# A change to a kernel

A Trainium2 kernel in raw Bass. Each change is traced through the code before it is run; then its result is given, and at the end why.

## The inputs

From the reference program:

~~~python
kernel_name = 'mk_flamingo_gated_d1_seqx_r4_070a16'
~~~

The reference program's inputs, by name, type and shape:

~~~text
x: float32 [16, 112, 256]
ctx_1024: float32 [16, 375, 256]
mask_BxS2_if0: int32 [16, 375]
g_xattn: float32 [1]
g_ffn: float32 [1]
L0_xattn_Wq: float32 [256, 256]
L0_xattn_Wk: float32 [256, 256]
L0_xattn_Wv: float32 [256, 256]
L0_xattn_Wo: float32 [256, 256]
L0_xattn_bo: float32 [256]
L0_ffn_ln_w: float32 [256]
L0_ffn_ln_b: float32 [256]
L0_ffn_router_w: float32 [256, 8]
L0_ffn_gate_w: float32 [8, 256, 512]
L0_ffn_up_w: float32 [8, 256, 512]
L0_ffn_down_w: float32 [8, 512, 256]
L0_ffn_sh_gate: float32 [256, 512]
L0_ffn_sh_up: float32 [256, 512]
L0_ffn_sh_down: float32 [512, 256]
~~~

## The kernel

This version passes the check below. Parts that the changes do not touch are left out, as marked.

~~~python
from contextlib import ExitStack
import concourse.bass as bass
from concourse import mybir
F32 = mybir.dt.float32
BF16 = mybir.dt.bfloat16
I32 = mybir.dt.int32
U32 = mybir.dt.uint32
ALU = mybir.AluOpType
ACT = mybir.ActivationFunctionType
AX = mybir.AxisListType
B, S, D = 16, 112, 256
NK = 375
H, HD = 16, 16
E, FF = 8, 512
EPS = 1e-5
P = 128
T = B * S
KC = D // P
FC = FF // P
# ... lines 20 to 31 left out
G, GB = 4, 4
GT = GB * S
# ... lines 34 to 36 left out
def build(nc, x, ctx, g_xattn, g_ffn, Wq, Wk, Wv, Wo, bo, ln_w, ln_b, router_w, gate_w, up_w, down_w,
          sh_gate, sh_up, sh_down, out):
    stack = ExitStack()
    with stack:
        def sem(name):
            return stack.enter_context(nc.semaphore(name))
        def sb(name, shape, dt=F32, scope=stack):
            return scope.enter_context(nc.sbuf_tensor(name, shape, dt))
        def bank(name, n=1):
            return stack.enter_context(nc.psum_tensor(name, [P, n * 512], F32))
        def need(eng, s, count):
            if not (isinstance(count, int) and count <= 0):
                eng.wait_ge(s, count)
# ... lines 50 to 58 left out
        ed = sb("ed", [P, E, FC, D])
        sg = sb("sg", [P, KC, FF])
        su = sb("su", [P, KC, FF])
        sd = sb("sd", [P, FC, D])
        rw = sb("rw", [P, KC, E])
        lnw = sb("lnw", [S, D])
        lnb = sb("lnb", [S, D])
# ... lines 66 to 73 left out
        rstd2 = sb("rstd2", [S, B])
# ... lines 75 to 77 left out
        lower = sb("lower", [S, S])
        ones = sb("ones", [S, P])
        iota_e = sb("iota_e", [S, E])
        iota_t = sb("iota_t", [P, TILES])
        start_t = sb("start_t", [P, TILES])
        raw = ExitStack()
# ... lines 84 to 90 stand in the diff
        kp = sb("kp", [P, 2, PARTS, NK], BF16, scope=s1)
        kr = sb("kr", [P, 2, NK], scope=s1)
        vst = [sb(f"vst{p}", [P, 3, H, VW], scope=s1) for p in range(2)]
        wkT = sb("wkT", [P, KC, D], scope=s1)
# ... lines 95 to 106 left out
        pT = [sb(f"pT{hh}", [P, 3, HQ], scope=s1) for hh in range(2)]
        turned = sb("turned", [P, NB, 32], scope=s1)
        rec = sb("rec", [P, NB], scope=s1)
        scaled = sb("scaled", [P, NB, 32], scope=s1)
# ... lines 111 to 116 stand in the diff
        silu = [sb(f"silu{p}", [P, GT], scope=s2) for p in range(2)]
        hT = sb("hT", [P, FC, GT], scope=s2)
        lgT = sb("lgT", [E, GT], scope=s2)
        lg = sb("lg", [S, GB, E], scope=s2)
        top = sb("top", [S, GB], scope=s2)
        score = sb("score", [S, GB], scope=s2)
        eq = sb("eq", [S, GB, E], scope=s2)
        pick = sb("pick", [S, GB], scope=s2)
        hot = sb("hot", [S, B, E], scope=s2)
        before = sb("before", [S, B + 1, E], scope=s2)
        tot = sb("tot", [P, E], scope=s2)
        tot_i = sb("tot_i", [P, E], I32, scope=s2)
        ntile = sb("ntile", [P, E], scope=s2)
        upto = sb("upto", [P, E], scope=s2)
        first_row = sb("first_row", [P, E], scope=s2)
        passed = sb("passed", [P, TILES * E], scope=s2)
        texp = sb("texp", [P, TILES], scope=s2)
        texp_i = sb("texp_i", [P, TILES], I32, scope=s2)
        rank = sb("rank", [S, B, E], scope=s2)
        pos = sb("pos", [S, B], scope=s2)
        pos_i = sb("pos_i", [S, B], U32, scope=s2)
        xs = [sb(f"xs{p}", [P, XROW], scope=s2) for p in range(2)]
        who = [sb(f"who{p}", [P, 1], U32, scope=s2) for p in range(2)]
        xsT = sb("xsT", [P, KC, P], scope=s2)
        gact = sb("gact", [P, FF], scope=s2)
        hrow = sb("hrow", [P, FF], scope=s2)
        hrT = sb("hrT", [P, FC, P], scope=s2)
        resid = [sb(f"resid{p}", [P, D], scope=s2) for p in range(2)]
        orow = [sb(f"orow{p}", [P, D], scope=s2) for p in range(2)]
        s2.close()
        pair = bank("pair", 2)
        single = [bank(f"single{n}") for n in range(2, 8)]
        b0, b1 = pair[:, 0:512], pair[:, 512:1024]
        b2, b3, b4, b5, b6, b7 = (s[:, :] for s in single)
# ... lines 151 to 161 left out
        st_ok = sem("st_ok")
# ... lines 163 to 183 left out
        wo_done, x2_ok = sem("wo_done"), sem("x2_ok")
# ... lines 185 to 187 left out
        xft_done, xft_a, xft_v = sem("xft_done"), sem("xft_a"), sem("xft_v")
        lgT_done, lgT_ok, lg_done = sem("lgT_done"), sem("lgT_ok"), sem("lg_done")
        rt = sem("rt")
        tanh_top, score_ok, xe_ok = sem("tanh_top"), sem("score_ok"), sem("xe_ok")
        g_done, u_done, silu_ok, h_ok = sem("g_done"), sem("u_done"), sem("silu_ok"), sem("h_ok")
        dn_done, y_ok, resid_out = sem("dn_done"), sem("y_ok"), sem("resid_out")
        rank_done, rk = sem("rank_done"), sem("rk")
# ... lines 195 to 204 left out
        def stats(ve, first, cols=slice(0, B)):
            me, mo = st[:, cols, 1], st[:, cols, 4]
            ve_, vo = st[:, cols, 2], st[:, cols, 5]
            nc.vector.tensor_tensor(mean[:, cols], me, mo, ALU.add).then_inc(lnv, 1)
            nc.vector.tensor_tensor(tmp[:, cols], me, mo, ALU.subtract).then_inc(lnv, 1)
            nc.vector.tensor_tensor(var[:, cols], ve_, vo, ALU.add).then_inc(lnv, 1)
            ve.wait_ge(lnv, first + 3)
            nc.vector.tensor_scalar(mean[:, cols], mean[:, cols], 0.5, None, ALU.mult).then_inc(lnv, 1)
            nc.vector.tensor_tensor(tmp[:, cols], tmp[:, cols], tmp[:, cols], ALU.mult).then_inc(lnv, 1)
            nc.vector.tensor_scalar(var[:, cols], var[:, cols], 1.0 / D, None, ALU.mult).then_inc(lnv, 1)
            ve.wait_ge(lnv, first + 6)
            nc.vector.scalar_tensor_tensor(out=var[:, cols], in0=tmp[:, cols], scalar=0.25, in1=var[:, cols],
                                           op0=ALU.mult, op1=ALU.add).then_inc(lnv, 1)
        STATS_STEPS = 7
        block = stack.enter_context(nc.Block())
        def exists(b):
            return not isinstance(b, int) or b < B
        @block.sync
        def _(sp):
            def load_ctx(b, p):
                src = ctx[bass.ds(b, 1)]
# ... lines 226 to 241 left out
            for dst, src in ((bo_b, bo), (lnw, ln_w), (lnb, ln_b)):
                sp.dma_start(dst[:, :], src.rearrange("(a d) -> a d", a=1).broadcast_to([S, D])).then_inc(small_in, 16)
            for n, gate in enumerate((g_xattn, g_ffn)):
                sp.dma_start(gates[:, n:n + 1], gate.rearrange("(a d) -> a d", a=1).broadcast_to([P, 1])).then_inc(small_in, 16)
            def store_keys(b, o):
                sp.wait_ge(k3_ok, 2 * b + o + 1)
                sp.dma_start(k_dram[bass.ds(b, 1), o].rearrange("a t d e k -> (d e) (a t) k"), kp[:, o, :, :])\
                    .then_inc(k_out[o], 16)
            def load_stack(b, p, hh):
                need(sp, sc_done, 6 * b - 12 + 3 * hh + 3)
                sp.wait_ge(k_out[hh], 16 * b + 16)
                src = k_dram[bass.ds(b, 1), hh]
# ... lines 254 to 258 left out
                sp.dma_start(qst[p][0:ROWS, hh * HQ:(hh + 1) * HQ].rearrange("p (e q) -> p e q", q=S),
                             q_dram[hh, :, :, :, bass.ds(b * S, S)].rearrange("t d e q -> (t d) e q"))\
# ... lines 261 to 278 left out
            for p in range(2):
                for o in range(2):
                    sp.wait_ge(q_out[p][o], 16 * NPAIR * G // 2)
            sp.wait_ge(fill_ok, 3)
            with sp.Fori(0, TILES) as t:
                sp.dma_start(xs_dram[bass.ds(t * P, P), :], zrow[:, :]).then_inc(zero_out, 16)
# ... lines 285 to 292 left out
            def expert(e):
                for dst, w in ((eu, up_w), (ed, down_w)):
                    sp.dma_start(dst[:, bass.ds(e, 1), :, :],
                                 w[bass.ds(e, 1)].rearrange("e (k p) f -> p e k f", p=P)).then_inc(exp_in, 16)
# ... lines 297 to 306 left out
            for dst, w in ((sg, sh_gate), (su, sh_up), (sd, sh_down), (rw, router_w)):
                weight(dst[:, :, :], w).then_inc(sh_in, 16)
            sp.wait_ge(x2_ok, B)
            sp.wait_ge(zero_out, 16 * TILES)
            with sp.Fori(0, E) as e:
                sp.dma_start(eg[:, bass.ds(e, 1), :, :],
                             gate_w[bass.ds(e, 1)].rearrange("e (k p) f -> p e k f", p=P)).then_inc(exp_in, 16)
            out_rows = resid_dram.rearrange("(b s) d -> s b d", s=S)
            for g in range(G):
                sp.wait_ge(y_ok, 2 * g + 2)
                sp.dma_start(out_rows[:, GB * g:GB * g + GB, :], xall[:, GB * g:GB * g + GB, :]).then_inc(resid_out, 16)
            def load_rows(t, p):
                need(sp, xst_done, t - 1)
                need(sp, who_ok, t - 1)
                sp.dma_start(xs[p][:, :], xs_dram[bass.ds(t * P, P), :]).then_inc(xs_in[p], 16)
# ... lines 322 to 329 left out
        def _(pe):
            def tr(out_, in_, n):
                return nc.tensor.transpose(out_, in_, ident[0:n, 0:n])
            pe.wait_ge(ident_ok, 1)
            def turn_weight(n, out_bank):
                for k in range(KC):
                    for o in range(KC):
                        mm = tr(out_bank[:, k * D + o * P:k * D + (o + 1) * P], wraw[:, n, o, k * P:(k + 1) * P], P)
                mm.then_inc(wT_done, 1)
            pe.wait_ge(wk_in, 16)
            turn_weight(0, b0)
            def turn_ctx(b, p, i, k):
# ... lines 342 to 344 left out
                for c, (k0, n) in enumerate(KEY_CHUNKS):
                    mm = tr((b4, b5)[k][:, k0:k0 + n], cin[p][0:n, c, k * P:(k + 1) * P], n)
                mm.then_inc(ct_done, 1)
            def project_k(b, p, o):
                pe.wait_ge(ct_a, b + 1)
                pe.wait_ge(ct_v, b + 1)
                need(pe, kr_ok, 2 * b - 2 + o + 1)
                for k in range(KC):
                    mm = nc.tensor.matmul((b4, b5)[o][:, 0:NK], wkT[:, k, o * P:(o + 1) * P], ctxT[p][:, k, 0:NK],
                                          start=(k == 0), stop=(k == KC - 1))
                mm.then_inc(kmm, 1)
            def project_v(b, p, chunks, keys):
                o = chunks[0] // 2
                need(pe, kr_ok, keys)
                for c in chunks:
                    k0, n = KEY_CHUNKS[c]
                    for k in range(KC):
                        mm = nc.tensor.matmul((b4, b5)[o][0:n, (c % 2) * D:(c % 2 + 1) * D],
                                              ctxT[p][:, k, k0:k0 + n], wvT[:, k, :],
                                              start=(k == 0), stop=(k == KC - 1))
                mm.then_inc(vmm, 1)
# ... lines 366 to 368 left out
            turn_weight(1, b1)
            pe.wait_ge(wT_ok, 1)
            for o in range(2):
                project_k(0, 0, o)
# ... lines 373 to 376 left out
            turn_weight(2, b2)
            pe.wait_ge(wox_ok, 1)
            for g in range(4):
                for o in range(KC):
# ... lines 381 to 388 stand in the diff
                    need(pe, (xt_a, xt_v)[k], g)
                    for i in range(GB):
                        mm = tr((b6, b7)[k][:, i * S:(i + 1) * S], xn[:, i, k * P:(k + 1) * P], S)
                    mm.then_inc(xt_done, 1)
            def project_q(g, o):
# ... lines 394 to 396 left out
                for k in range(KC):
                    mm = nc.tensor.matmul((b0, b1, b2, b3)[2 * (g % 2) + o][:, 0:GT], wqT[:, k, o * P:(o + 1) * P],
                                          xnT[g % 2][:, k, :], start=(k == 0), stop=(k == KC - 1))
                mm.then_inc(qmm, 1)
# ... lines 401 to 406 stand in the diff
                for o in range(2):
                    project_q(g, o)
            def max_scores(b, p, heads):
                for h in heads:
# ... lines 411 to 413 left out
                    nc.tensor.matmul((b2, b3)[h % 2][0:S, 0:NK], qst[p][0:ROWS, h * S:(h + 1) * S],
                                     kst[p][0:ROWS, h * NK:(h + 1) * NK], start=True, stop=True).then_inc(smax, 1)
            def turn_max(b, p, hh):
                pe.wait_ge(mp_ok, 2 * b + hh + 1)
                need(pe, mt_ok, 2 * b + hh)
                need(pe, x2_ok, b - 2 + hh)
                for h in range(HH):
                    hd = hh * HH + h
                    mm = nc.tensor.transpose(b7.bitcast(BF16)[ROWS:STACK, h * S:(h + 1) * S], mparts[:, hd, :],
                                             identb[0:S, 0:S])
                mm.then_inc(mt_done, 1)
            def scores(b, p, hh, c):
# ... lines 426 to 430 left out
                for h in range(HH):
                    hd = hh * HH + h
                    at = (h // 4) * 512 + (h % 4) * S
                    mm = nc.tensor.matmul(pair[:, at:at + S], kst[p][:, hd * NK + k0:hd * NK + k0 + P],
# ... lines 435 to 450 left out
            def output(b, turns):
                pe.wait_ge(att_ok, b + 1)
                pe.wait_ge(mt_ok, turns)
                for g in range(4):
                    mm = nc.tensor.matmul(b7[0:S, 0:D], att[:, g * S:(g + 1) * S], woT[:, g, :],
                                          start=(g == 0), stop=(g == 3))
                mm.then_inc(wo_done, 1)
            def batch(b, p, i, first=False):
# ... lines 459 to 469 left out
                if exists(b + 2):
                    project_k(b + 2, p, 0)
                scores(b, p, 0, 1)
                maxima(4, 5)
                if exists(b + 2):
                    project_k(b + 2, p, 1)
                scores(b, p, 0, 2)
                maxima(6, 7)
                if nxt:
                    project_v(b + 1, 1 - p, (0, 1), keys)
                scores(b, p, 1, 0)
                maxima(8, 9)
                if nxt:
                    turn_max(b + 1, 1 - p, 0)
                    project_v(b + 1, 1 - p, (2,), keys + 1)
# ... lines 485 to 492 left out
                maxima(14, 15)
                if exists(b + 3):
                    turn_ctx(b + 3, 1 - p, i + 1 + p, 1)
# ... lines 496 to 504 stand in the diff
            for k in range(KC):
                turn_ctx(2, 0, 1, k)
                max_scores(0, 0, (12 + 2 * k, 13 + 2 * k))
# ... lines 508 to 515 left out
            values(B - 1, 1, 1)
            def turn_xf(g):
                pe.wait_ge(xfb_ok, g + 1)
                need(pe, y_ok, 2 * g - 2)
# ... lines 520 to 526 stand in the diff
                pe.wait_ge(xft_v, g + 1)
                need(pe, rt, ROUTER_STEPS * (g - 1) + 1)
                for k in range(KC):
                    mm = nc.tensor.matmul(b2[0:E, 0:GT], rw[:, k, :], xfT[:, k, bass.ds(GT * g, GT)],
# ... lines 531 to 593 stand in the diff
            pe.wait_ge(v_v, B)
            pe.wait_ge(const_ok, 4)
            for g in range(G):
                group(g, last=(g == G - 1))
            def expert_of(t):
                return nc.tensor.value_load(texp_i[0:1, bass.ds(t, 1)], min_val=0, max_val=E - 1)
            def turn_rows(t, p, i):
                pe.wait_ge(xs_in[p], 16 * i + 16)
                need(pe, xst_ok, t)
                for k in range(KC):
                    mm = tr(b0[:, k * P:(k + 1) * P], xs[p][:, k * P:(k + 1) * P], P)
                mm.then_inc(xst_done, 1)
            def tile_product(w, e, out_bank, done):
                for k in range(KC):
                    mm = nc.tensor.matmul(out_bank, xsT[:, k, :], w[:, bass.ds(e, 1), k, :].rearrange("p a f -> p (a f)"),
                                          start=(k == 0), stop=(k == KC - 1))
                mm.then_inc(done, 1)
            def turn_hidden(t):
                pe.wait_ge(hrow_ok, t + 1)
                need(pe, hrt_ok, t)
                for f in range(FC):
                    mm = tr(b1[:, f * P:(f + 1) * P], hrow[:, f * P:(f + 1) * P], P)
                mm.then_inc(ht_done, 1)
            def tile_down(t, e):
                pe.wait_ge(hrt_ok, t + 1)
                need(pe, orow_ok, t)
                for f in range(FC):
                    mm = nc.tensor.matmul(b7[:, 0:D], hrT[:, f, :], ed[:, bass.ds(e, 1), f, :].rearrange("p a d -> p (a d)"),
                                          start=(f == 0), stop=(f == FC - 1))
                mm.then_inc(dt_done, 1)
            def tile(t, p, i, first=False, last=False):
# ... lines 625 to 632 left out
                if not last:
# ... lines 634 to 636 left out
            pe.wait_ge(y_ok, 2 * G)
            pe.wait_ge(rk, RANK_STEPS)
# ... lines 639 to 647 left out
            tile(TILES - 1, 0, TILES // 2, last=True)
# ... lines 649 to 651 left out
        def _(act):
# ... lines 653 to 663 left out
            put_weight(0, wkT, b0)
# ... lines 665 to 668 left out
            def first_part(b, o):
                act.wait_ge(kmm, 2 * b + o + 1)
                need(act, k_out[o], 16 * b)
                copy(kp[:, o, 0, :], (b4, b5)[o][:, 0:NK]).then_inc(k1_ok, 1)
            def second_part(b, o):
                act.wait_ge(kr_ok, 2 * b + o + 1)
                copy(kp[:, o, 1, :], kr[:, o, :]).then_inc(k2_ok, 1)
# ... lines 676 to 681 left out
            copy(wvT[:, :, :].rearrange("p k d -> p (k d)"), b1).then_inc(wT_ok, 1)
            for o in range(2):
                first_part(0, o)
            put_ctx(1, 1)
# ... lines 686 to 695 stand in the diff
                act.wait_ge(xt_done, 2 * g + 1)
                need(act, qmm, 2 * g - 2)
                copy(xnT[g % 2][:, 0, :], b6[:, 0:GT]).then_inc(xt_a, 1)
            def q_first(g, o):
                act.wait_ge(qmm, 2 * g + o + 1)
                need(act, q_out[g % 2][o], 16 * NPAIR * (g // 2))
                copy(qp[g % 2][o][:, 0, :], (b0, b1, b2, b3)[2 * (g % 2) + o][:, 0:GT]).then_inc(q1_ok, 1)
            def q_second(g, o):
# ... lines 704 to 711 stand in the diff
                q_second(g, 0)
                q_second(g, 1)
            def exps(b, hh, c):
                n = KEY_CHUNKS[c][1]
# ... lines 716 to 721 left out
            def put_max(b, p, hh):
                act.wait_ge(mt_done, 2 * b + hh + 1)
                need(act, sc_done, 6 * b - 12 + 3 * hh + 3)
                copy(qst[p][ROWS:STACK, hh * HQ:(hh + 1) * HQ], b7.bitcast(BF16)[ROWS:STACK, 0:HQ])\
                    .then_inc(mt_ok, 1)
            def batch(b, p):
# ... lines 728 to 730 left out
                if exists(b + 2):
                    first_part(b + 2, 0)
                exps(b, 0, 1)
                if exists(b + 2):
                    second_part(b + 2, 0)
                    first_part(b + 2, 1)
                exps(b, 0, 2)
                if exists(b + 2):
                    second_part(b + 2, 1)
# ... lines 740 to 751 left out
            act.wait_ge(q3_ok, 2 * G)
            for p in range(2):
                for o in range(2):
                    act.wait_ge(q_out[p][o], 16 * NPAIR * G // 2)
# ... lines 756 to 762 left out
            def put_xf(g):
                act.wait_ge(xft_done, 2 * g + 1)
                copy(xfT[:, 0, bass.ds(GT * g, GT)], b0[:, 0:GT]).then_inc(xft_a, 1)
            def silu_chunk(g, f):
                n = FC * g + f
                act.wait_ge(g_done, n + 1)
                need(act, h_ok, n - 1)
# ... lines 770 to 774 left out
            def group(g, last=False):
                silu_chunk(g, 0)
                silu_chunk(g, 1)
                if not last:
# ... lines 779 to 781 left out
                if not last:
# ... lines 783 to 785 left out
            for g in range(G):
                group(g, last=(g == G - 1))
            def put_rows(t):
                act.wait_ge(xst_done, t + 1)
                copy(xsT[:, :, :].rearrange("p k n -> p (k n)"), b0[:, 0:D]).then_inc(xst_ok, 1)
            def tile(t, last=False):
# ... lines 792 to 794 left out
                if not last:
# ... lines 796 to 800 left out
            tile(TILES - 1, last=True)
        @block.vector
        def _(ve):
# ... lines 804 to 807 left out
            def put_wo():
                ve.wait_ge(woT_done, 1)
                for n in range(2):
                    nc.vector.tensor_copy(woT[:, 2 * n:2 * n + 2, :].rearrange("p g d -> p (g d)"), (b3, b7)[n])\
                        .then_inc(woT_ok, 1)
            def spread_wo():
                ve.wait_ge(w2_in, 32)
                ve.wait_ge(fill_ok, 1)
                for o in range(KC):
                    last = nc.vector.tensor_copy(woX[:, o, :, :, 0, :],
                                                 wraw[:, 3, o, :].rearrange("p (g j d) -> p g j d", g=4, j=4))
                last.then_inc(wox_ok, 1)
# ... lines 820 to 823 left out
            def rest(b, o):
                ve.wait_ge(k1_ok, 2 * b + o + 1)
                need(ve, k3_ok, 2 * b - 1 + o)
                nc.vector.tensor_tensor(kr[:, o, :], (b4, b5)[o][:, 0:NK], kp[:, o, 0, :], ALU.subtract).then_inc(kr_ok, 1)
# ... lines 828 to 832 left out
            def statistics(b):
                nc.vector.bn_stats(st[:, bass.ds(b, 1), :].rearrange("p a n -> p (a n)"),
                                   xall[:, bass.ds(b, 1), :].rearrange("p a n -> p (a n)")).then_inc(st_ok, 1)
# ... lines 836 to 839 left out
            for o in range(2):
                rest(0, o)
            for b in range(4, 8):
                statistics(b)
            put_ctx(1, 1)
            for b in range(8, B):
                statistics(b)
# ... lines 847 to 855 stand in the diff
                    b = GB * g + i
                    nc.vector.tensor_scalar(xn[:, i, :], xall[:, b, :], mean[:, b:b + 1], rstd[:, b:b + 1],
                                            ALU.subtract, ALU.mult).then_inc(xn_ok, 1)
            def put_x(g):
                ve.wait_ge(xt_done, 2 * g + 2)
                need(ve, qmm, 2 * g - 2)
                nc.vector.tensor_copy(xnT[g % 2][:, 1, :], b7[:, 0:GT]).then_inc(xt_v, 1)
            def q_rest(g, o):
                ve.wait_ge(q1_ok, 2 * g + o + 1)
                need(ve, q3_ok, 2 * g - 1 + o)
                nc.vector.tensor_tensor(qr[o][:, :], (b0, b1, b2, b3)[2 * (g % 2) + o][:, 0:GT], qp[g % 2][o][:, 0, :],
# ... lines 867 to 877 stand in the diff
                for h in heads:
                    ve.wait_ge(smax, 16 * b + h + 1)
                    if h % HH == 0:
                        need(ve, mp_ok, 2 * b - 1 + h // HH)
                    nc.vector.tensor_reduce(negmax[:, h:h + 1], (b2, b3)[h % 2][0:S, 0:NK], AX.X, ALU.max,
                                            negate=True).then_inc(red, 1)
            def split_max(b, hh):
                own = slice(hh * HH, (hh + 1) * HH)
# ... lines 886 to 901 left out
            def add_attention(b):
                ve.wait_ge(wo_done, b + 1)
                xb = xall[:, bass.ds(b, 1), :].rearrange("p a n -> p (a n)")
                nc.vector.scalar_tensor_tensor(out=xb, in0=b7[0:S, 0:D], scalar=tanhs[0:S, 0:1], in1=xb,
                                               op0=ALU.mult, op1=ALU.add).then_inc(x2_ok, 1)
                ve.wait_ge(x2_ok, b + 1)
                nc.vector.bn_stats(st[:, bass.ds(b, 1), :].rearrange("p a n -> p (a n)"), xb).then_inc(st_ok, 1)
            def batch(b, p, first=False):
# ... lines 910 to 916 left out
                if exists(b + 2):
                    rest(b + 2, 0)
# ... lines 919 to 922 left out
                if exists(b + 2):
                    rest(b + 2, 1)
# ... lines 925 to 951 left out
            def normalise(g):
                need(ve, base_ok, g)
                for i in range(GB):
# ... lines 955 to 964 stand in the diff
                if b == B - GB + 1:
                    ve.wait_ge(st_ok, 2 * B - GB)
                    stats(ve, STATS_STEPS, slice(0, B - GB))
                if b == B - 2:
# ... lines 969 to 974 stand in the diff
                nc.vector.tensor_copy(xfT[:, 1, bass.ds(GT * g, GT)], b1[:, 0:GT]).then_inc(xft_v, 1)
            def put_logits(g):
                ve.wait_ge(lgT_done, g + 1)
                nc.vector.tensor_copy(lgT[:, :], b2[0:E, 0:GT]).then_inc(lgT_ok, 1)
            def router(g):
                n = ROUTER_STEPS * g
                ve.wait_ge(lg_done, g + 1)
                nc.vector.tensor_copy(lg[:, :, :].rearrange("p b e -> p (b e)"), b2[0:S, GT:GT + GB * E]).then_inc(rt, 1)
# ... lines 983 to 985 left out
                nc.vector.tensor_tensor(eq[:, :, :], lg[:, :, :], top[:, :, None].broadcast_to([S, GB, E]), ALU.is_equal)\
                    .then_inc(rt, 1)
                ve.wait_ge(rt, n + 3)
                nc.vector.scalar_tensor_tensor(out=eq[:, :, :], in0=eq[:, :, :], scalar=-float(E),
                                               in1=iota_e[:, None, :].broadcast_to([S, GB, E]),
                                               op0=ALU.mult, op1=ALU.add).then_inc(rt, 1)
# ... lines 992 to 994 left out
                nc.vector.scalar_tensor_tensor(out=hot[:, bass.ds(GB * g, GB), :],
                                               in0=iota_e[:, None, :].broadcast_to([S, GB, E]), scalar=-float(E),
                                               in1=pick[:, :, None].broadcast_to([S, GB, E]),
                                               op0=ALU.add, op1=ALU.is_equal).then_inc(rt, 1)
                for i in range(GB):
                    ve.wait_ge(rt, n + 6 + i)
                    b = GB * g + i
                    nc.vector.tensor_tensor(before[:, bass.ds(b + 1, 1), :], before[:, bass.ds(b, 1), :],
                                            hot[:, bass.ds(b, 1), :], ALU.add).then_inc(rt, 1)
                ve.wait_ge(tanh_top, g + 1)
                nc.vector.tensor_scalar(score[:, :], score[:, :], 0.5, 0.5, ALU.mult, ALU.add).then_inc(score_ok, 1)
# ... lines 1006 to 1012 stand in the diff
                ve.wait_ge(silu_ok, n + 1)
                ve.wait_ge(u_done, n + 1)
                if f == 0:
                    need(ve, dn_done, 2 * g)
                nc.vector.tensor_tensor(hT[:, f, :], silu[f % 2][:, :], (b4, b6)[f % 2][:, 0:GT], ALU.mult).then_inc(h_ok, 1)
            def add_shared(g, j):
                ve.wait_ge(dn_done, 2 * g + j + 1)
                if j == 0:
                    ve.wait_ge(base_ok, g + 1)
                xb = xall[:, GB * g + 2 * j:GB * g + 2 * j + 2, :]
                nc.vector.scalar_tensor_tensor(out=xb, in0=(b7, b0)[j][0:S, :].rearrange("p (a n) -> p a n", a=2),
# ... lines 1024 to 1030 stand in the diff
                                        start_t[:, None, :].broadcast_to([P, E, TILES]), ALU.is_gt).then_inc(rk, 1)
                ve.wait_ge(rk, 2)
                nc.vector.tensor_reduce(ntile[:, :], by_expert, AX.X, ALU.add).then_inc(rk, 1)
                ve.wait_ge(rk, 3)
                nc.vector.tensor_copy(upto[:, 0:1], ntile[:, 0:1]).then_inc(rk, 1)
                for e in range(1, E):
                    ve.wait_ge(rk, 3 + e)
                    nc.vector.tensor_tensor(upto[:, e:e + 1], upto[:, e - 1:e], ntile[:, e:e + 1], ALU.add).then_inc(rk, 1)
                ve.wait_ge(rk, 11)
                nc.vector.tensor_tensor(first_row[:, :], upto[:, :], ntile[:, :], ALU.subtract).then_inc(rk, 1)
                by_tile = passed[:, :].rearrange("p (t e) -> p t e", e=E)
                nc.vector.tensor_tensor(by_tile, iota_t[:, :, None].broadcast_to([P, TILES, E]),
# ... lines 1043 to 1049 stand in the diff
                nc.vector.tensor_reduce(texp[:, :], by_tile, AX.X, ALU.add).then_inc(rk, 1)
                ve.wait_ge(rk, 16)
                nc.vector.tensor_reduce(pos[:, :], rank[:, :, :], AX.X, ALU.add).then_inc(rk, 1)
                nc.vector.tensor_scalar(texp_i[:, :], texp[:, :], float(E - 1), None, ALU.min).then_inc(rk, 1)
                ve.wait_ge(rk, 17)
# ... lines 1055 to 1073 stand in the diff
                hidden(g, 2)
                if g + 1 < G:
                    put_logits(g + 1)
                hidden(g, 3)
# ... lines 1078 to 1087 stand in the diff
                ve.wait_ge(ut_done, t + 1)
                need(ve, ht_done, t)
                nc.vector.tensor_tensor(hrow[:, :], gact[:, :], b4, ALU.mult).then_inc(hrow_ok, 1)
            def put_hidden(t):
                ve.wait_ge(ht_done, t + 1)
                need(ve, dt_done, t)
                nc.vector.tensor_copy(hrT[:, :, :].rearrange("p f n -> p (f n)"), b1).then_inc(hrt_ok, 1)
            def finish_rows(t, p, i):
# ... lines 1096 to 1098 left out
                nc.vector.scalar_tensor_tensor(out=orow[p][:, :], in0=b7[:, 0:D], scalar=tanhs[:, 1:2], in1=resid[p][:, :],
                                               op0=ALU.mult, op1=ALU.add).then_inc(orow_ok, 1)
# ... lines 1101 to 1113 left out
        def _(pool):
            nc.gpsimd.memset(ident[:, :], 0.0).then_inc(ident_z, 1)
            pool.wait_ge(ident_z, 1)
            nc.gpsimd.affine_select(out=ident[:, :], in_=ident[:, :], compare_op=ALU.not_equal, fill=1.0, base=0,
# ... lines 1118 to 1122 left out
            nc.gpsimd.memset(ones[:, :], 1.0).then_inc(fill_ok, 1)
            pool.wait_ge(fill_ok, 5)
            nc.gpsimd.affine_select(out=lower[:, :], in_=ones[:, 0:S], compare_op=ALU.is_gt, fill=0.0, base=0,
                                    pattern=[[1, S]], channel_multiplier=-1).then_inc(const_ok, 1)
            for dst, first, step, n in ((iota_e, E, 1, E), (iota_t, 0, 1, TILES), (start_t, 0, P, TILES)):
                nc.gpsimd.iota(dst[:, :], pattern=[[step, n]], base=first, channel_multiplier=0,
# ... lines 1129 to 1131 left out
                need(pool, ones_k, 2 * p)
                nc.gpsimd.memset(kst[p][ROWS:STACK, :], 1.0).then_inc(ones_k, 1)
                nc.gpsimd.memset(kst[p][0:ROWS, H * NK:H * NK + 16], 0.0).then_inc(ones_k, 1)
            pool.wait_ge(ones_k, 4)
# ... lines 1136 to 1149 stand in the diff
                    nc.gpsimd.tensor_tensor(qp[g % 2][o][:, 2, :], qr[o][:, :], qp[g % 2][o][:, 1, :], ALU.subtract)\
                        .then_inc(q3_ok, 1)
            pool.wait_ge(ones_k, 4)
            pool.wait_ge(tanh_ok, 1)
            nc.gpsimd.tensor_scalar(bo_b[:, :], bo_b[:, :], tanhs[0:S, 0:1], 0.0, ALU.mult, ALU.add).then_inc(tb_ok, 1)
            pool.wait_ge(tb_ok, 1)
            pool.wait_ge(xn_ok, B)
            nc.gpsimd.tensor_tensor(xall[:, :, :], xall[:, :, :], bo_b[:, None, :].broadcast_to([S, B, D]),
                                    ALU.add).then_inc(xb_ok, 1)
            def rsqrt(first, cols):
# ... lines 1160 to 1162 left out
                def plus_eps(src):
                    nc.gpsimd.tensor_scalar(tmp[:, cols], src[:, cols], EPS, 1.0, ALU.add, ALU.mult).then_inc(rs_ok, 1)
                pool.wait_ge(lnv, STATS_STEPS * (2 + (first - 2) // 6))
                plus_eps(var)
                step(first + 1, rstd, tmp, mhalf, ALU.pow)
                step(first + 2, tmp, var, rstd, ALU.mult)
                step(first + 3, tmp, tmp, rstd, ALU.mult)
                pool.wait_ge(rs_ok, first + 4)
                plus_eps(tmp)
# ... lines 1172 to 1178 stand in the diff
                    .then_inc(xn2_scaled, 1)
                pool.wait_ge(xn2_scaled, g + 1)
                xg = xall[:, GB * g:GB * g + GB, :]
                nc.gpsimd.tensor_tensor(xg, xg, xn2[:, :, :], ALU.add).then_inc(base_ok, 1)
            def scale_out(b):
                pool.wait_ge(rec_ok, b + 1)
                need(pool, att_ok, b)
                nc.gpsimd.tensor_tensor(scaled[:, :, :], turned[:, :, :], rec[:, :, None].broadcast_to([P, NB, 32]),
                                        ALU.mult).then_inc(scaled_ok, 1)
            def batch(b):
                if exists(b + 2):
                    third_part(b + 2, 0)
                scale_out(b - 1)
                if exists(b + 2):
                    third_part(b + 2, 1)
            for o in range(2):
                third_part(2, o)
            batch(1)
            with pool.Fori(2, B - 2) as b:
                batch(b)
            batch(B - 2)
            rsqrt(2, slice(0, B - GB))
            shift(0)
# ... lines 1202 to 1213 stand in the diff
            pool.wait_ge(xe_ok, B)
            pool.wait_ge(s2_fill, 3)
            for b in range(B):
                nc.gpsimd.indirect_dma_start(out=xs_dram[:, :], out_offset=bass.IndirectOffsetOnAxis(ap=pos_i[:, b:b + 1], axis=0),
                                             in_=xe[:, b, :], in_offset=None).then_inc(scat, 16)
            def fetch(t):
# ... lines 1220 to 1225 left out
                nc.gpsimd.indirect_dma_start(out=resid[p][:, :], out_offset=None, in_=resid_dram[:, :],
                                             in_offset=bass.IndirectOffsetOnAxis(ap=who[p][:, 0:1], axis=0),
                                             bounds_check=T - 1, oob_is_err=False).then_inc(resid_in[p], 16)
            def store(t):
                p = t % 2
                pool.wait_ge(orow_ok, t + 1)
                nc.gpsimd.indirect_dma_start(out=out.rearrange("b s d -> (b s) d"),
                                             out_offset=bass.IndirectOffsetOnAxis(ap=who[p][:, 0:1], axis=0),
                                             in_=orow[p][:, :], in_offset=None,
                                             bounds_check=T - 1, oob_is_err=False).then_inc(out_done[p], 16)
            pool.wait_ge(resid_out, 16 * G)
# ... lines 1237 to 1262 left out
~~~

## The check

Each version is built for the chip and then run in the instruction-level simulator with its race detector on. The run must end, and the outputs must be finite and agree with the reference within bounds. A version can fail by a data race, a semaphore race, a deadlock, NaN or inf, wrong values, a read of memory that it has not written, or a refusal by the build. The simulator fills memory that was never written with NaN and refuses most reads of bytes that still belong to an earlier tile. The race detector takes semaphore waits and drains, with what follows from them, as order. Queue order serves between TensorE's matmuls and transposes, except in the row-tile case below; on another engine it does not order a compute instruction's write after an earlier compute instruction's read, whatever the distance. It also counts as data races, when nothing orders them, two engines on one PSUM bank and 32-partition quadrant, reads included; two matmuls from different row tiles of one tiling mode into one bank and quadrant; and two Pool instructions in which different Q7 cores both read or both write the same 16 partitions, the cores being counted from each operand's start partition. A wait on an engine's compute instruction covers its earlier compute instructions. Most reads of SBUF or PSUM bytes last written under another tensor's name are refused, padding included.

## Change 1, to the kernel above

~~~diff
--- before.py
+++ after.py
@@ -84,7 +84,7 @@
         wraw = sb("wraw", [P, 4, KC, D], scope=raw)
         raw.close()
         xn2 = sb("xn2", [S, GB, D])
-        xf = sb("xf", [S, GB, D])
+        xf0 = sb("xf0", [S, GB, D])
         s1 = ExitStack()
         cin = [sb(f"cin{p}", [P, 3, D], scope=s1) for p in range(2)]
         ctxT = [sb(f"ctxT{p}", [P, KC, NK + 1], scope=s1) for p in range(2)]
@@ -111,6 +111,7 @@
         att = sb("att", [P, 4 * S], scope=s1)
         s1.close()
         s2 = ExitStack()
+        xf = [xf0, sb("xf1", [S, GB, D], scope=s2)]
         eg = sb("eg", [P, E, KC, FF], scope=s2)
         xfT = sb("xfT", [P, KC, T], scope=s2)
         xe = sb("xe", [S, B, XROW], scope=s2)
@@ -381,8 +382,6 @@
                     mm = tr((b3, b7)[g // 2][:, (g % 2) * D + o * P:(g % 2) * D + (o + 1) * P],
                             woX[:, o, g].rearrange("p j two d -> p (j two d)"), P)
             mm.then_inc(woT_done, 1)
-            for o in range(2):
-                project_k(1, 1, o)
             def turn_x(g):
                 pe.wait_ge(xn_ok, GB * (g + 1))
                 for k in range(KC):
@@ -401,6 +400,8 @@
             pe.wait_ge(wT_ok, 3)
             pe.wait_ge(woT_ok, 2)
             turn_x(0)
+            for o in range(2):
+                project_k(1, 1, o)
             for g in range(G):
                 if g + 1 < G:
                     turn_x(g + 1)
@@ -496,9 +497,9 @@
                 values(b, p, 0)
             pe.wait_ge(ones_k, 4)
             pe.wait_ge(turn_base, 1)
+            project_v(0, 0, (0, 1), 3)
             pe.wait_ge(qr_ok, 2 * G)
             max_scores(0, 0, (0, 1, 2, 3))
-            project_v(0, 0, (0, 1), 3)
             max_scores(0, 0, (4, 5, 6, 7))
             project_v(0, 0, (2,), 4)
             max_scores(0, 0, (8, 9, 10, 11))
@@ -520,7 +521,7 @@
                 for k in range(KC):
                     need(pe, (xft_a, xft_v)[k], g)
                     for i in range(GB):
-                        mm = tr((b0, b1)[k][:, i * S:(i + 1) * S], xf[:, i, k * P:(k + 1) * P], S)
+                        mm = tr((b0, b1)[k][:, i * S:(i + 1) * S], xf[g % 2][:, i, k * P:(k + 1) * P], S)
                     mm.then_inc(xft_done, 1)
             def router_logits(g):
                 pe.wait_ge(xft_a, g + 1)
@@ -531,63 +532,59 @@
                                           start=(k == 0), stop=(k == KC - 1))
                 mm.then_inc(lgT_done, 1)
             def turn_logits(g):
+                pe.wait_ge(lgT_ok, g + 1)
                 for i in range(GB):
                     mm = tr(b2[0:S, GT + i * E:GT + (i + 1) * E], lgT[:, i * S:(i + 1) * S], E)
                 mm.then_inc(lg_done, 1)
-            def gate_up(g, f, last=False):
+            def gate_up(g, f):
                 n = FC * g + f
                 for w, banks, free, done in ((sg, (b3, b5), silu_ok, g_done), (su, (b4, b6), h_ok, u_done)):
                     need(pe, free, n - 1)
-                    if f == FC - 1 and w is su and not last:
-                        pe.wait_ge(lgT_ok, g + 2)
                     for k in range(KC):
                         mm = nc.tensor.matmul(banks[f % 2][:, 0:GT], w[:, k, f * P:(f + 1) * P],
                                               xfT[:, k, bass.ds(GT * g, GT)], start=(k == 0), stop=(k == KC - 1))
                     mm.then_inc(done, 1)
-            def down(g, last=False):
-                pe.wait_ge(h_ok, FC * g + FC)
-                for j in range(2):
-                    need(pe, y_ok, 2 * g - 1 + j)
-                    if j == 0 and last:
-                        pe.wait_ge(rk, 14)
-                    if j == 0 and isinstance(g, int) and g == 0:
-                        pe.wait_ge(x2_ok, B)
-                    for i in range(2):
-                        for f in range(FC):
-                            at = (2 * j + i) * S
-                            mm = nc.tensor.matmul((b7, b0)[j][0:S, i * D:(i + 1) * D], hT[:, f, at:at + S], sd[:, f, :],
-                                                  start=(f == 0), stop=(f == FC - 1))
-                    mm.then_inc(dn_done, 1)
+            def down(g, j):
+                need(pe, y_ok, 2 * g - 1 + j)
+                if g == 0 and j == 0:
+                    pe.wait_ge(x2_ok, B)
+                for i in range(2):
+                    for f in range(FC):
+                        if j == 0 and i == 0:
+                            pe.wait_ge(h_ok, FC * g + f + 1)
+                        at = (2 * j + i) * S
+                        mm = nc.tensor.matmul((b7, b0)[j][0:S, i * D:(i + 1) * D], hT[:, f, at:at + S], sd[:, f, :],
+                                              start=(f == 0), stop=(f == FC - 1))
+                mm.then_inc(dn_done, 1)
             def ranks():
                 pe.wait_ge(rt, ROUTER_STEPS * G)
-                pe.wait_ge(y_ok, 2 * (G - 1) - 1)
-                nc.tensor.matmul(b7[0:S, 0:B * E], lower[:, :], hot[:, :, :].rearrange("p b e -> p (b e)"),
+                nc.tensor.matmul(b2[0:S, 0:B * E], lower[:, :], hot[:, :, :].rearrange("p b e -> p (b e)"),
                                  start=True, stop=False)
-                nc.tensor.matmul(b7[0:S, 0:B * E], ones[:, 0:S], before[:, 0:B, :].rearrange("p b e -> p (b e)"),
+                nc.tensor.matmul(b2[0:S, 0:B * E], ones[:, 0:S], before[:, 0:B, :].rearrange("p b e -> p (b e)"),
                                  start=False, stop=True)
-                nc.tensor.matmul(b7[:, B * E:(B + 1) * E], ones[:, :], before[:, B, :], start=True, stop=True)\
+                nc.tensor.matmul(b2[:, B * E:(B + 1) * E], ones[:, :], before[:, B, :], start=True, stop=True)\
                     .then_inc(rank_done, 1)
             def group(g, last=False):
                 gate_up(g, 0)
-                if last:
-                    ranks()
                 gate_up(g, 1)
                 if not last:
                     turn_xf(g + 1)
                 gate_up(g, 2)
                 if not last:
                     router_logits(g + 1)
-                gate_up(g, 3, last)
+                gate_up(g, 3)
                 if not last:
                     turn_logits(g + 1)
-                down(g, last)
+                down(g, 0)
+                if g == G - 2:
+                    ranks()
+                down(g, 1)
             pe.wait_ge(exp_ok, 6 * B)
             pe.wait_ge(red, H * B)
             turn_xf(0)
             pe.wait_ge(sh_in, 64)
             router_logits(0)
             output(B - 1, 2 * B)
-            pe.wait_ge(lgT_ok, 1)
             turn_logits(0)
             pe.wait_ge(turned_ok, B)
             pe.wait_ge(v_a, B)
@@ -686,10 +683,6 @@
             for o in range(2):
                 second_part(0, o)
             put_weight(2, wqT, b2)
-            for o in range(2):
-                first_part(1, o)
-            for o in range(2):
-                second_part(1, o)
             act.wait_ge(small_in, 80)
             nc.scalar.activation(tanhs[:, :], gates[:, :], ACT.Tanh).then_inc(tanh_ok, 1)
             def put_x(g):
@@ -704,8 +697,13 @@
                 act.wait_ge(qr_ok, 2 * g + o + 1)
                 copy(qp[g % 2][o][:, 1, :], qr[o][:, :]).then_inc(q2_ok, 1)
             put_x(0)
+            for o in range(2):
+                first_part(1, o)
+            put_x(1)
+            for o in range(2):
+                second_part(1, o)
             for g in range(G):
-                if g + 1 < G:
+                if 0 < g < G - 1:
                     put_x(g + 1)
                 q_first(g, 0)
                 q_first(g, 1)
@@ -847,9 +845,6 @@
             ve.wait_ge(st_ok, B)
             stats(ve, 0)
             spread_wo()
-            for o in range(2):
-                rest(1, o)
-            put_wo()
             def norm_x(g):
                 need(ve, xt_done, 2 * g)
                 for i in range(GB):
@@ -867,11 +862,16 @@
                                         ALU.subtract).then_inc(qr_ok, 1)
             ve.wait_ge(rs_ok, 2)
             norm_x(0)
+            put_wo()
             put_x(0)
+            norm_x(1)
+            for o in range(2):
+                rest(1, o)
             for g in range(G):
                 if g + 1 < G:
-                    norm_x(g + 1)
                     put_x(g + 1)
+                if g + 2 < G:
+                    norm_x(g + 2)
                 for o in range(2):
                     q_rest(g, o)
             def maxima(b, heads):
@@ -955,10 +955,12 @@
                     b = GB * g + i
                     nc.vector.tensor_scalar(xn2[:, i, :], xall[:, b, :], mean[:, b:b + 1], rstd[:, b:b + 1],
                                             ALU.subtract, ALU.mult).then_inc(xn2_ok, 1)
-                need(ve, xft_done, 2 * g)
+            def normalise_again(g):
+                need(ve, xft_done, 2 * g - 2)
                 for i in range(GB):
                     ve.wait_ge(xn2_ok, GB * g + i + 1)
-                    nc.vector.scalar_tensor_tensor(out=xf[:, i, :], in0=xn2[:, i, :], scalar=rstd2[:, GB * g + i:GB * g + i + 1],
+                    nc.vector.scalar_tensor_tensor(out=xf[g % 2][:, i, :], in0=xn2[:, i, :],
+                                                   scalar=rstd2[:, GB * g + i:GB * g + i + 1],
                                                    in1=lnw[:, :], op0=ALU.mult, op1=ALU.mult).then_inc(xf_ok, 1)
             for b in range(B - 4, B):
                 batch(b, b % 2)
@@ -969,6 +971,7 @@
                     ve.wait_ge(rs_ok, 8)
                     ve.wait_ge(small_in, 80)
                     normalise(0)
+                    normalise_again(0)
             turn_out(B - 1)
             def put_xf(g):
                 ve.wait_ge(xft_done, 2 * g + 2)
@@ -1006,7 +1009,7 @@
                 ve.wait_ge(score_ok, g + 1)
                 ve.wait_ge(xfb_ok, g + 1)
                 for i in range(GB):
-                    nc.vector.tensor_scalar(xe[:, bass.ds(GB * g + i, 1), 0:D].rearrange("p a n -> p (a n)"), xf[:, i, :],
+                    nc.vector.tensor_scalar(xe[:, bass.ds(GB * g + i, 1), 0:D].rearrange("p a n -> p (a n)"), xf[g % 2][:, i, :],
                                             score[:, i:i + 1], None, ALU.mult).then_inc(xe_ok, 1)
             def hidden(g, f):
                 n = FC * g + f
@@ -1024,7 +1027,7 @@
                                                scalar=tanhs[0:S, 1:2], in1=xb, op0=ALU.mult, op1=ALU.add).then_inc(y_ok, 1)
             def tiles_and_places():
                 ve.wait_ge(rank_done, 1)
-                nc.vector.tensor_copy(tot[:, :], b7[:, B * E:(B + 1) * E]).then_inc(rk, 1)
+                nc.vector.tensor_copy(tot[:, :], b2[:, B * E:(B + 1) * E]).then_inc(rk, 1)
                 ve.wait_ge(rk, 1)
                 by_expert = passed[:, :].rearrange("p (e t) -> p e t", e=E)
                 nc.vector.tensor_tensor(by_expert, tot[:, :, None].broadcast_to([P, E, TILES]),
@@ -1043,7 +1046,7 @@
                                         upto[:, None, :].broadcast_to([P, TILES, E]), ALU.is_ge).then_inc(rk, 1)
                 ve.wait_ge(rk, 12)
                 nc.vector.scalar_tensor_tensor(out=rank[:, :, :], in0=first_row[0:S, None, :].broadcast_to([S, B, E]),
-                                               scalar=float(P), in1=b7[0:S, 0:B * E].rearrange("p (b e) -> p b e", e=E),
+                                               scalar=float(P), in1=b2[0:S, 0:B * E].rearrange("p (b e) -> p b e", e=E),
                                                op0=ALU.mult, op1=ALU.add).then_inc(rk, 1)
                 ve.wait_ge(rk, 14)
                 nc.vector.tensor_tensor(rank[:, :, :], rank[:, :, :], hot[:, :, :], ALU.mult).then_inc(rk, 1)
@@ -1055,19 +1058,19 @@
                 nc.vector.tensor_copy(pos_i[:, :], pos[:, :]).then_inc(rk, 1)
             put_xf(0)
             turn_back(B - 1)
+            normalise(1)
             put_logits(0)
+            normalise_again(1)
             add_attention(B - 1)
             nc.vector.memset(before[:, 0, :], 0.0).then_inc(s2_init, 1)
-            ve.wait_ge(st_ok, 2 * B)
-            stats(ve, 2 * STATS_STEPS, slice(B - GB, B))
             ve.wait_ge(const_ok, 4)
             ve.wait_ge(s2_init, 1)
             router(0)
-            normalise(1)
             for g in range(G):
                 hidden(g, 0)
-                if g == G - 1:
-                    tiles_and_places()
+                if g == 0:
+                    ve.wait_ge(st_ok, 2 * B)
+                    stats(ve, 2 * STATS_STEPS, slice(B - GB, B))
                 hidden(g, 1)
                 if g + 1 < G:
                     put_xf(g + 1)
@@ -1078,10 +1081,13 @@
                 if g + 1 < G:
                     router(g + 1)
                 add_shared(g, 0)
+                if g + 2 == G:
+                    tiles_and_places()
                 if g + 2 == G - 1:
                     ve.wait_ge(rs_ok, 14)
                 if g + 2 < G:
                     normalise(g + 2)
+                    normalise_again(g + 2)
                 add_shared(g, 1)
             def hidden_rows(t):
                 ve.wait_ge(gact_ok, t + 1)
@@ -1136,14 +1142,15 @@
             def third_part(b, o):
                 pool.wait_ge(k2_ok, 2 * b + o + 1)
                 nc.gpsimd.tensor_tensor(kp[:, o, 2, :], kr[:, o, :], kp[:, o, 1, :], ALU.subtract).then_inc(k3_ok, 1)
-            for b in range(2):
-                for o in range(2):
-                    third_part(b, o)
+            for o in range(2):
+                third_part(0, o)
             pool.wait_ge(lnv, STATS_STEPS)
             pool.wait_ge(fill_ok, 4)
             nc.gpsimd.tensor_scalar(tmp[:, :], var[:, :], EPS, 1.0, ALU.add, ALU.mult).then_inc(rs_ok, 1)
             pool.wait_ge(rs_ok, 1)
             nc.gpsimd.tensor_tensor(rstd[:, :], tmp[:, :], mhalf[:, :], ALU.pow).then_inc(rs_ok, 1)
+            for o in range(2):
+                third_part(1, o)
             for g in range(G):
                 for o in range(2):
                     pool.wait_ge(q2_ok, 2 * g + o + 1)
@@ -1172,7 +1179,7 @@
                 step(first + 5, rstd2, tmp, mhalf, ALU.pow)
             def shift(g):
                 pool.wait_ge(xf_ok, GB * g + GB)
-                nc.gpsimd.tensor_tensor(xf[:, :, :], xf[:, :, :], lnb[:, None, :].broadcast_to([S, GB, D]), ALU.add)\
+                nc.gpsimd.tensor_tensor(xf[g % 2][:, :, :], xf[g % 2][:, :, :], lnb[:, None, :].broadcast_to([S, GB, D]), ALU.add)\
                     .then_inc(xfb_ok, 1)
             def base(g):
                 nc.gpsimd.tensor_scalar(xn2[:, :, :], xn2[:, :, :], tanhs[0:S, 1:2], 0.0, ALU.mult, ALU.add)\
@@ -1202,12 +1209,13 @@
             batch(B - 1)
             base(0)
             scale_out(B - 1)
+            shift(1)
+            base(1)
             rsqrt(8, slice(B - GB, B))
-            pool.wait_ge(x2_ok, B)
             nc.gpsimd.iota(xe[:, :, D].bitcast(I32), pattern=[[S, B]], base=0, channel_multiplier=1).then_inc(s2_fill, 1)
             for p in range(2):
                 nc.gpsimd.memset(resid[p][:, :], 0.0).then_inc(s2_fill, 1)
-            for g in range(1, G):
+            for g in range(2, G):
                 shift(g)
                 base(g)
             pool.wait_ge(rk, RANK_STEPS)
~~~

### Trace

1. Hunks in order.
- `xf` becomes `xf0`, same size. `xf1` is new, first in scope s2, 4 x 256 x 4 = 4096 bytes, and every s2 tensor moves up 4096.
- PE: `project_k(1, 1, o)` (b4, b5) moves from before `turn_x(0)` to after it. `project_v(0, 0, (0, 1), 3)` moves before the `qr_ok` wait.
- `turn_xf` reads `xf[g % 2]`. `turn_logits` takes the `lgT_ok` wait. `down` splits into j=0 and j=1. `ranks` moves to b2 in group 2 and loses its `y_ok` wait.
- Act: the parts of keys 1 move around `put_x(0)` and `put_x(1)`.
- Vector: `put_wo`, `norm_x`, `rest(1)` are reordered, `normalise_again` is split off, stats and `tiles_and_places` move, and b7 becomes b2.
- Pool: `third_part(1)` comes after rstd, `shift(1)`/`base(1)` are early, and the `x2_ok` wait is gone.

2. Can the prologue deadlock? PE reaches `woT_done`, then waits `wT_ok` 3 (Act `put_weight(2)`, ahead of every moved Act item) and `woT_ok` 2. Vector's `put_wo` now follows `norm_x(0)`, which needs `rs_ok` 2. Pool gives that after `third_part(0, o)` and `lnv` 7, and neither waits on `woT_ok`. PE then runs `turn_x(0)` and `project_k(1)`. The latter needs `kr_ok` 1 and 2 and `ct_a`, `ct_v` 2, all made by earlier items.
Act: `put_x(0)` (xt_done 1), `first_part(1, o)` (kmm 3, 4), then `put_x(1)` (xt_done 3). PE `turn_x(1)` needs `xn_ok` 8 and `xt_a`, `xt_v` 1. Vector has done `put_x(0)` and `norm_x(1)` (xt_done 2) before `rest(1)`, so xn_ok 8 arrives. Act `second_part(1)` then finds `kr_ok` 3, 4. The chain ends.

3. Loop trips. Act calls `put_x` for 0 and 1 outside, then g=1 gives 2 and g=2 gives 3, because of `0 < g < G - 1`. Vector: put_x(1), (2), (3) at g=0, 1, 2, and norm_x(2), (3) at g=0, 1. Middle trip g=1: `put_x(2)` waits xt_done 6 and qmm 2. PE has issued `project_q(0)` and `turn_x(2)` in that order, and the latter needs xn_ok 12 from Vector's g=0 trip. Vector's `q_rest(1, o)` needs q3_ok 1, 2. Pool reaches that after `third_part(1)`, fed by Act. Every index occurs once.

4. Overwrites in the prologue. xn: `norm_x(g)` waits `xt_done` 2g. kp part 0: `first_part(1)` waits `k_out[o]` 16. kr: `rest(1, o)` waits `k3_ok` 1, 2. b7 and b3 are read by `put_wo`; `turn_x` and the q products come after `woT_ok` 2. b4 for `project_v(0, ...)` needs `kr_ok` 3, which is `rest(1, 0)`, itself behind Act's `k1_ok` 3. The move across `qr_ok` touches only b4, while that wait protects the q banks.

5. Is `xf1` laid over live s1 bytes? It covers `cin0` (3072 bytes) and 1024 of `cin1`. The writer is Vector's `normalise_again(1)`. The last cin readers are PE's `turn_ctx(14)` and `turn_ctx(15)`, whose `ct_done` the context copies wait on before project_k. `turn_back(15)` is far behind those. First bytes under the new name: Vector writes all of [S, GB, D], Pool `shift(1)` waits xf_ok 8, PE waits xfb_ok 2. No unwritten read.

6. The remaining s2 tensors: eg 4096 to 36864, xfT to 51200, xe about to 67.6K, lgT near 78.4K. eg is loaded after `x2_ok` B. xfT is written after `xft_done`, which covers PE's work up to turn_xf, while `output(15)` still reads woT and att. att is last in s1, behind pT (21504) and the key stacks, far above. woT's place is in left-out lines, so that overlap cannot be tested.

7. Space: visible fixed tensors are near 109,000 bytes with eu and wraw, perhaps 4096 more for woT. s2 now sums to about 96,600. The total is roughly 205,600 to 209,700 against about 208 KiB. It appears to fit, with the exact total hidden by left-out lines.

8. Does removing `pool.wait_ge(x2_ok, B)` expose the iota into xe and the resid memsets? Ahead of them stands `rsqrt(8, ...)`, which waits lnv 7 * (2 + 1) = 21. Vector's third stats waits `st_ok` 2B, after `add_attention(15)`. That carries the x2_ok order. Does it cycle? Vector reaches the stats after `hidden(0, 0)`, needing only PE's and Act's group 0, shift(0), and no later Pool item. Closed.

9. xn2 and xf reuse. `normalise(1)` waits base_ok 1; `base(0)` is ahead of `scale_out(15)` on Pool, and `turn_back(15)` comes before it on Vector. `base(1)` follows `shift(1)`, which waited xf_ok 8, so Vector's reads of xn2 and xall 4..7 are over. `normalise_again(2)` writes xf0: `xft_done` 2 covers PE's read; the xe reads in router(0) are on Vector itself, where queue order does not serve, but the wait on `xn2_ok` 9 covers Vector's earlier instructions. Trip 3 is alike: xft_done 4, xn2_ok 13, rs_ok 14.

10. Router in b2. `turn_logits(g)` waits lgT_ok g+1, so Vector's read of b2 is over and lgT is filled. The next `router_logits` waits `rt` for the lg copy. The lgT rewrite follows `lgT_done`, behind the earlier transposes.

11. `ranks` at g=2: PE has issued turn_logits(3), then down(2, 0). It waits rt for router(3), which Vector runs before `add_shared(2, 0)`. No cycle, and b2's reads are done. Start flags keep their sequence: the third product clears bits only after the first pair has accumulated. `tiles_and_places` waits rank_done; b2 is not written again before the tile phase, gated by `rk`. Then PE's down(2, 1) feeds add_shared(2, 1). The old rk 14 wait guarded b7, which ranks no longer uses.

12. `down`: f=0..3 wait h_ok 4g+1..4g+4 before the first reads. j=0 needs y_ok 2g-1, j=1 needs 2g; b0 at g=0 is free since router_logits(1) waited xft_a 2. hT is rewritten after dn_done 2g. The last group needs y_ok 5, then 6.

13. Order of the zero DMAs before the scatter: the printed Pool lines show no such wait, and the part that supplies it is left out. The removed rank waits (y_ok, rk) never came from sync.

14. No fault has followed from the printed lines. The riskiest new access is `xf1` with the shifted s2 layout, closed for cin by the `ct_done` chain; the removed x2_ok wait is closed by lnv 21. Remaining doubt lies in hidden placements and the space total. The forecast is a pass.

Verdict before the run: it passes the check (chance of passing: 84 in 100).

### Result

The version passed the check.

## Why change 1 passed

A near version deadlocked:

~~~text
DeadlockException: Deadlock detected!
simulate(): machine quiescent with 19 timeline(s) still parked — deadlock:
  core 0 I-3229: parked on SemWait { wait: SyncWait { sync_type: semaphore, id: 123, ant_name: Some("xt_done"), wait_mode: sem_ge_imm, wait_value: Some(1), wait_reg: None }, receive_overhead_ns: 8 }
  core 0 I-3776: parked on SemWait { wait: SyncWait { sync_type: semaphore, id: 121, ant_name: Some("rs_ok"), wait_mode: sem_ge_imm, wait_value: Some(2), wait_reg: None }, receive_overhead_ns: 7 }
[cut]
~~~

From that version to this one:

~~~diff
--- before.py
+++ after.py
@@ -1143,7 +1143,6 @@
                 pool.wait_ge(k2_ok, 2 * b + o + 1)
                 nc.gpsimd.tensor_tensor(kp[:, o, 2, :], kr[:, o, :], kp[:, o, 1, :], ALU.subtract).then_inc(k3_ok, 1)
-            for b in range(2):
-                for o in range(2):
-                    third_part(b, o)
+            for o in range(2):
+                third_part(0, o)
             pool.wait_ge(lnv, STATS_STEPS)
             pool.wait_ge(fill_ok, 4)
@@ -1151,4 +1150,6 @@
             pool.wait_ge(rs_ok, 1)
             nc.gpsimd.tensor_tensor(rstd[:, :], tmp[:, :], mhalf[:, :], ALU.pow).then_inc(rs_ok, 1)
+            for o in range(2):
+                third_part(1, o)
             for g in range(G):
                 for o in range(2):
~~~

The fragile place is the start of the normalise chain. The change puts Act's `second_part(1, o)` behind `put_x(0)` and `put_x(1)`. Act's `put_x(0)` waits for `xt_done` 1 from PE's `turn_x(0)`. That needs `xn_ok` 4 from Vector's `norm_x(0)`, which stands behind `ve.wait_ge(rs_ok, 2)`.

Pool supplies `rs_ok` 2 with the `ALU.pow` into `rstd`. Here, of Pool's waits on other engines, only those of `third_part(0, o)` and the one on `lnv` precede that. `third_part(0, o)` needs `k2_ok` 1 and 2, which Act makes before any `put_x`.

The near version kept `for b in range(2):` ahead of rstd. Its `third_part(1, 0)` waits for `k2_ok` 3, which comes only after Act's `put_x(0)`. This closes a ring of Pool, Act, PE and Vector. The message shows two links: I-3229 parked on `xt_done` 1, likely Act's `put_x(0)`, and I-3776 parked on `rs_ok` 2, likely Vector's wait. The Pool and PE entries are cut, so those links come from the code.

Moving `third_part(1, o)` below the `rstd` instruction breaks the ring. The kernel before the change could keep both batches early because nothing that feeds `k2_ok` 3 and 4 stood behind `rs_ok` 2: PE ran `project_k(1, 1, o)` before `turn_x(0)`, Vector ran `rest(1, o)` before its `rs_ok` wait, and Act ran `second_part(1, o)` before `put_x(0)`. The deciding rule, from the code and the message, is that a parked wait holds everything behind it on its queue. The near version's cycle would also hang on a chip; not run there.

The trace in hindsight. The forecast was right. Step 2 decided it: it names `third_part(0, o)` and `lnv` 7 as what Pool needs before `rs_ok` 2. It tests them only against `woT_ok`, and never shows that `k2_ok` 1 and 2 precede Act's `put_x(0)`, nor that `third_part(1, o)` would close a ring there.

Step 8 is false in "needing only PE's and Act's group 0, shift(0)": Vector also passes `normalise(1)`, which needs `base_ok` 1, and `turn_back(B - 1)`, behind `scale_out(B - 1)`. Both Pool items precede `rsqrt(8, ...)`, so no cycle follows.

Steps 6 and 7 rested on left-out lines. The result settles the space total, the overlay and the zero-to-scatter order for this simulator and checker.

To carry over. When work on one engine is moved behind a new wait, list every consumer of its increments on the other engines. Check that none stands ahead of the instruction that finally feeds that new wait.
